# A change to a kernel

A Trainium2 kernel in Tile. Each change is traced through the code before it is run; then its result is given, and at the end why.

## The inputs

The reference program's inputs, by name, type and shape:

~~~text
x: float32 [64, 128, 256]
ctx_1024: float32 [64, 128, 256]
mask_BxSxS2_ik1: int32 [64, 128, 128]
L0_attn_W_attn: float32 [256, 768]
L0_attn_b_attn: float32 [768]
L0_attn_W_proj: float32 [256, 256]
L0_attn_b_proj: float32 [256]
L0_attn_bias_table: float32 [32, 16]
L0_xattn_Wq: float32 [256, 256]
L0_xattn_Wk: float32 [256, 256]
L0_xattn_Wv: float32 [256, 256]
L0_xattn_Wo: float32 [256, 256]
L0_ffn_w_gate: float32 [704, 256]
L0_ffn_w_up: float32 [704, 256]
L0_ffn_w_down: float32 [256, 704]
~~~

## The kernel

This version passes the check below.

~~~python
import math
from contextlib import ExitStack
import concourse.bass as bass
import concourse.tile as tile
from concourse import mybir
from concourse.masks import make_identity
from concourse._compat import with_exitstack
F32 = mybir.dt.float32
BF16 = mybir.dt.bfloat16
I32 = mybir.dt.int32
AF = mybir.ActivationFunctionType
ALU = mybir.AluOpType
AX = mybir.AxisListType
P = 128
NB, T, C = 64, 128, 256
H, DK = 16, 16
NHG, NHR = 4, 4
NBUCKET = 32
FF = 704
QB = 16
GB = 4
GT = GB * T
NEG = -(2.0**100)
EPS = 1e-5
BELOW_ONE = 1.0 - 2.0**-24
ROUND_C = 1.5 * 2.0**22
EXP_BITS = 0x7F800000
WB = 88
NKD = 6
@with_exitstack
def kernel_body(
    ctx: ExitStack,
    tc: tile.TileContext,
    x, cx, mask, wq1, wk1, wv1, bq1, bk1, bv1, wp1, bp1, table, onehot, flip,
    wq2, wk2, kone, wv2, wo2, w_gate, w_up, w_down, out,
):
    nc = tc.nc
    PSUM = bass.MemoryType.PSUM
    const = ctx.enter_context(tc.tile_pool(name="const", bufs=1))
    ps_mm = ctx.enter_context(tc.tile_pool(name="ps_mm", bufs=4, space=PSUM))
    ps_sc = ctx.enter_context(tc.tile_pool(name="ps_sc", bufs=4, space=PSUM))
    def mm_tile(name):
        return ps_mm.tile([P, 512], F32, tag="mm", name=name)
    ident = const.tile([P, P], F32, name="ident")
    make_identity(nc, ident)
    ident_b = const.tile([P, P], BF16, name="ident_b")
    nc.vector.tensor_copy(ident_b, ident)
    eps_t = const.tile([P, 1], F32, name="eps_t")
    nc.vector.memset(eps_t, EPS)
    def load_w(src, name):
        t = const.tile([P, src.shape[0] // P, src.shape[1]], F32, name=name)
        nc.sync.dma_start(t, src.rearrange("(c p) n -> p c n", p=P))
        return t
    def load_rows(src, name):
        t = const.tile([P, src.shape[1]], F32, name=name)
        nc.sync.dma_start(t, src.to_broadcast([P, src.shape[1]]))
        return t
    def load_flat(src, name):
        t = const.tile(list(src.shape), F32, name=name)
        nc.sync.dma_start(t, src)
        return t
    wk2_sb, wv2_sb = load_w(wk2, "wk2_sb"), load_w(wv2, "wv2_sb")
    wq1_sb, wk1_sb, wv1_sb = load_w(wq1, "wq1_sb"), load_w(wk1, "wk1_sb"), load_w(wv1, "wv1_sb")
    wp1_sb = load_w(wp1, "wp1_sb")
    wq2_sb, wo2_sb = load_w(wq2, "wq2_sb"), load_w(wo2, "wo2_sb")
    bq1_sb, bk1_sb, kone_sb = load_flat(bq1, "bq1_sb"), load_flat(bk1, "bk1_sb"), load_flat(kone, "kone_sb")
    bv1_sb, bp1_sb = load_rows(bv1, "bv1_sb"), load_rows(bp1, "bp1_sb")
    NPAD = 3
    pads = []
    for i in range(NPAD):
        t = const.tile([P, NHG, P], F32, name=f"pad{i}")
        nc.gpsimd.memset(t, 0.0)
        pads.append(t)
    def fp4(pool, dst, src, rows, n, tag, nm):
        nb = n // QB
        amax = pool.tile([P, nb], F32, tag=f"{tag}_amax", name=f"amax_{nm}")[:rows]
        rec = pool.tile([P, nb], F32, tag=f"{tag}_rec", name=f"rec_{nm}")[:rows]
        xn = pool.tile([P, n], F32, tag=f"{tag}_xn", name=f"xn_{nm}")[:rows]
        st = pool.tile([P, n], F32, tag=f"{tag}_st", name=f"st_{nm}")[:rows]
        def blk(ap):
            return ap.rearrange("p (b k) -> p b k", k=QB)
        def bcast(ap):
            return ap.unsqueeze(2).to_broadcast([rows, nb, QB])
        nc.vector.tensor_reduce(amax, blk(src), AX.X, ALU.max, apply_absolute_value=True)
        nc.vector.tensor_scalar(amax, amax, 1.0 / 6.0, 1e-12, ALU.mult, ALU.max)
        nc.vector.reciprocal(rec, amax)
        nc.vector.tensor_tensor(blk(xn), blk(src), bcast(rec), ALU.mult)
        nc.vector.tensor_scalar(xn, xn, BELOW_ONE, None, ALU.mult)
        nc.vector.tensor_scalar(xn.bitcast(I32), xn.bitcast(I32), 1, None, ALU.bitwise_or)
        nc.vector.tensor_scalar(st.bitcast(I32), xn.bitcast(I32), EXP_BITS, None, ALU.bitwise_and)
        nc.vector.tensor_scalar(st, st, 1.0, ROUND_C, ALU.max, ALU.mult)
        nc.vector.tensor_tensor(xn, xn, st, ALU.add)
        nc.gpsimd.tensor_tensor(xn, xn, st, ALU.subtract)
        nc.gpsimd.tensor_tensor(blk(dst), blk(xn), bcast(amax), ALU.mult)
    wgu = const.tile([P, 2, 2, FF], F32, name="wgu")
    wd = const.tile([P, NKD, C], F32, name="wd")
    bias_q = const.tile([P, NHR, NHG, T], F32, name="bias_q")
    bias_k = const.tile([P, NHR, NHG, T], F32, name="bias_k")
    with tc.tile_pool(name="bprep", bufs=1) as bp, tc.tile_pool(
        name="bdram", bufs=1, space=bass.MemoryType.DRAM
    ) as bd:
        tab_sb = bp.tile([NBUCKET + 1, H], F32, name="tab_sb")
        nc.scalar.dma_start(tab_sb, table)
        oh_sb = bp.tile([NBUCKET + 1, 2, 256], F32, name="oh_sb")
        nc.scalar.dma_start(oh_sb, onehot)
        flip_sb = bp.tile([P, P], F32, name="flip_sb")
        nc.scalar.dma_start(flip_sb, flip)
        line = mm_tile("line")
        nc.tensor.matmul(line[:H, :], tab_sb, oh_sb.rearrange("b o j -> b (o j)"), start=True, stop=True)
        line_sb = bp.tile([H, 2, 256], F32, name="line_sb")
        nc.vector.tensor_copy(line_sb.rearrange("h o j -> h (o j)"), line[:H, :])
        line_d = bd.tile([H, 2, 256], F32, name="line_d")
        nc.sync.dma_start(line_d, line_sb)
        for o, dst in ((0, bias_q), (1, bias_k)):
            rev = bp.tile([P, NHR, NHG, T], F32, name=f"rev{o}")
            for r in range(NHR):
                src = bass.AP(
                    tensor=line_d.tensor,
                    offset=line_d.offset + r * 512 + o * 256,
                    ap=[[1, P], [NHR * 512, NHG], [1, T]],
                )
                nc.sync.dma_start(rev[:, r], src)
            for r in range(NHR):
                fp = mm_tile(f"fl{o}{r}")
                nc.tensor.matmul(fp, flip_sb, rev[:, r].rearrange("p g t -> p (g t)"), start=True, stop=True)
                nc.scalar.copy(dst[:, r].rearrange("p g t -> p (g t)"), fp)
    with tc.tile_pool(name="wprep", bufs=1) as wpool:
        for m, src in ((0, w_gate), (1, w_up)):
            wn = wpool.tile([P, 8, C], F32, tag="wn", name=f"wn{m}")
            wf = wn.rearrange("p a k -> p (a k)")
            nc.scalar.dma_start(wn[:WB], src.rearrange("(a p) k -> p a k", p=WB))
            fp4(wpool, wf[:WB], wf[:WB], WB, 8 * C, "w", f"w{m}")
            for a in range(8):
                tp = mm_tile(f"wt{m}{a}")
                for k in range(2):
                    nc.tensor.transpose(tp[:, k * P : k * P + WB], wn[:WB, a, k * P : (k + 1) * P], ident[:WB, :WB])
                nc.scalar.copy(
                    wgu[:, :, m, a * WB : (a + 1) * WB],
                    tp[:, : 2 * P].rearrange("p (k n) -> p k n", k=2)[:, :, :WB],
                )
        wn = wpool.tile([P, 2, FF], F32, tag="wn", name="wnd")
        wf = wn.rearrange("p a k -> p (a k)")
        nc.scalar.dma_start(wn, w_down.rearrange("(a p) k -> p a k", p=P))
        fp4(wpool, wf, wf, P, 2 * FF, "w", "wd")
        for kt in range(NKD):
            kn = min(P, FF - kt * P)
            tp = mm_tile(f"wdt{kt}")
            for a in range(2):
                nc.tensor.transpose(tp[:kn, a * P : (a + 1) * P], wn[:, a, kt * P : kt * P + kn], ident)
            nc.scalar.copy(wd[:kn, kt, :], tp[:kn, :C])
    io = ctx.enter_context(tc.tile_pool(name="io", bufs=2))
    act = ctx.enter_context(tc.tile_pool(name="act", bufs=1))
    qk = ctx.enter_context(tc.tile_pool(name="qk", bufs=2))
    att = ctx.enter_context(tc.tile_pool(name="att", bufs=2))
    ff = ctx.enter_context(tc.tile_pool(name="ff", bufs=1))
    small = ctx.enter_context(tc.tile_pool(name="small", bufs=4))
    n_pad = [0]
    def layernorm(src, nm):
        st = small.tile([P, GB, 6], F32, tag="bn", name=f"bn_{nm}")
        mv = small.tile([P, GB, 2], F32, tag="mv", name=f"mv_{nm}")
        for b in range(GB):
            nc.vector.bn_stats(st[:, b], src[:, b])
            nc.vector.bn_aggr(mv[:, b], st[:, b])
        rs = small.tile([P, GB], F32, tag="rs", name=f"rs_{nm}")
        nc.scalar.activation(rs, mv[:, :, 1], AF.Sqrt, bias=eps_t)
        nc.vector.reciprocal(rs, rs)
        xn = act.tile([P, GB, C], F32, tag="xn", name=f"ln_{nm}")
        for b in range(GB):
            nc.vector.tensor_scalar(
                xn[:, b], src[:, b], mv[:, b, 0:1], rs[:, b : b + 1], ALU.subtract, ALU.mult
            )
        return xn
    def transposed(src, tag, nm):
        dst = act.tile([P, 2, GT], F32, tag=tag, name=f"tr_{nm}")
        for c in range(2):
            tp = mm_tile(f"tp_{nm}_{c}")
            for b in range(GB):
                nc.tensor.transpose(tp[:, b * T : (b + 1) * T], src[:, b, c * P : (c + 1) * P], ident)
            nc.scalar.copy(dst[:, c], tp)
        return dst
    def heads_t(srcT, w, tag, nm, bias=None, scale=None):
        dst = qk.tile([P, NHG, GT], F32, tag=tag, name=f"{tag}_{nm}")
        for g in range(NHG):
            pp = mm_tile(f"pp_{tag}_{nm}_{g}")
            for c in range(2):
                nc.tensor.matmul(pp, w[:, c, g * P : (g + 1) * P], srcT[:, c], start=(c == 0), stop=(c == 1))
            if bias is None:
                nc.scalar.mul(dst[:, g], pp, scale)
            elif scale is None:
                nc.scalar.activation(dst[:, g], pp, AF.Identity, bias=bias[:, g : g + 1])
            else:
                nc.vector.tensor_scalar(dst[:, g], pp, bias[:, g : g + 1], scale, ALU.add, ALU.mult)
        return dst
    def values(srcT, w, nm, bias=None):
        dst = qk.tile([P, GB, H, DK + 1], F32, tag="v", name=f"v_{nm}")
        nc.gpsimd.memset(dst[:, :, :, DK : DK + 1], 1.0)
        for b in range(GB):
            vp = mm_tile(f"vp_{nm}_{b}")
            for c in range(2):
                nc.tensor.matmul(vp[:, :C], srcT[:, c, b * T : (b + 1) * T], w[:, c], start=(c == 0), stop=(c == 1))
            v3 = vp[:, :C].rearrange("p (h d) -> p h d", d=DK)
            if bias is None:
                nc.scalar.copy(dst[:, b, :, :DK], v3)
            else:
                nc.vector.tensor_tensor(
                    dst[:, b, :, :DK], v3, bias.rearrange("p (h d) -> p h d", d=DK), ALU.add
                )
        return dst
    def scores(lhs, rhs, b, nm, nmask=None, transposed_out=False, rhs_local=False):
        cols = slice(b * T, (b + 1) * T)
        banks = [ps_sc.tile([P, NHG, T], F32, tag="sc", name=f"sc_{nm}_{r}") for r in range(NHR)]
        for g in range(NHG):
            for r in range(NHR):
                rows = slice(32 * r, 32 * r + 32)
                nc.tensor.matmul(
                    banks[r][:, g],
                    lhs[rows, g, cols],
                    rhs[rows, g, :] if rhs_local else rhs[rows, g, cols],
                    start=(nmask is None or g == 0),
                    stop=(nmask is None),
                    skip_group_check=nmask is not None,
                )
        if nmask is not None:
            for r in range(NHR):
                m, i4 = nmask[:, b], ident_b
                l, rr = (m, i4) if transposed_out else (i4, m)
                nc.tensor.matmul(
                    banks[r],
                    l,
                    rr.unsqueeze(1).to_broadcast([P, NHG, T]),
                    start=False,
                    stop=True,
                    skip_group_check=True,
                )
        return banks
    def attention(b, qT, kT, v, nm, nmask=None):
        pad = pads[n_pad[0] % NPAD]
        n_pad[0] += 1
        banks = scores(qT, kT, b, f"{nm}a", nmask)
        for r in range(NHR):
            src = banks[r]
            if nmask is None:
                src = att.tile([P, NHG, T], F32, tag="sb", name=f"sb_{nm}_{r}")
                nc.vector.tensor_tensor(src, banks[r], bias_q[:, r], ALU.add)
            nc.vector.tensor_reduce(pad[:, :, 32 * r : 32 * r + 1], src, AX.X, ALU.max, negate=True)
        pt = mm_tile(f"pt_{nm}")
        for g in range(NHG):
            nc.tensor.transpose(pt[:, g * T : (g + 1) * T], pad[:, g], ident)
        qa = att.tile([P, NHG, T], F32, tag="qa", name=f"qa_{nm}")
        nc.vector.tensor_tensor(
            qa, pt.rearrange("p (g t) -> p g t", g=NHG), qT[:, :, b * T : (b + 1) * T], ALU.add
        )
        banks = scores(kT, qa, b, f"{nm}b", nmask, transposed_out=True, rhs_local=True)
        pr = att.tile([P, NHR, NHG, T], F32, tag="pr", name=f"pr_{nm}")
        for r in range(NHR):
            src = banks[r]
            if nmask is None:
                src = pr[:, r]
                nc.vector.tensor_tensor(src, banks[r], bias_k[:, r], ALU.add)
            nc.scalar.activation(pr[:, r], src, AF.Exp)
        yp = mm_tile(f"yp_{nm}")
        y3 = yp[:, : H * (DK + 1)].rearrange("p (h d) -> p h d", d=DK + 1)
        for g in range(NHG):
            for r in range(NHR):
                h = 4 * g + r
                nc.tensor.matmul(y3[:, h], pr[:, r, g], v[:, b, h], start=True, stop=True)
        rden = small.tile([P, H], F32, tag="rden", name=f"rden_{nm}")
        nc.vector.reciprocal(rden, y3[:, :, DK])
        y = att.tile([P, C], F32, tag="y", name=f"y_{nm}")
        nc.vector.tensor_tensor(
            y.rearrange("p (h d) -> p h d", d=DK),
            y3[:, :, :DK],
            rden.unsqueeze(2).to_broadcast([P, H, DK]),
            ALU.mult,
        )
        return y
    def project(y, w, resid, dst, nm):
        tp = mm_tile(f"yt_{nm}")
        for c in range(2):
            nc.tensor.transpose(tp[:, c * P : (c + 1) * P], y[:, c * P : (c + 1) * P], ident)
        yT = att.tile([P, 2, T], F32, tag="yT", name=f"yT_{nm}")
        nc.scalar.copy(yT.rearrange("p c t -> p (c t)"), tp[:, :C])
        po = mm_tile(f"po_{nm}")
        for c in range(2):
            nc.tensor.matmul(po[:, :C], yT[:, c], w[:, c], start=(c == 0), stop=(c == 1))
        nc.vector.tensor_tensor(dst, po[:, :C], resid, ALU.add)
    for gi in range(NB // GB):
        bs = slice(gi * GB, (gi + 1) * GB)
        xg = io.tile([P, GB, C], F32, tag="xg", name=f"xg{gi}")
        nc.sync.dma_start(xg, x[bs].rearrange("b t d -> t b d"))
        cg = io.tile([P, GB, C], F32, tag="cg", name=f"cg{gi}")
        nc.sync.dma_start(cg, cx[bs].rearrange("b t d -> t b d"))
        mg = io.tile([P, GB, T], I32, tag="mg", name=f"mg{gi}")
        nc.sync.dma_start(mg, mask[bs].rearrange("b t s -> t b s"))
        lnT = transposed(layernorm(xg, f"a{gi}"), "lnT", f"a{gi}")
        qT = heads_t(lnT, wq1_sb, "qT", f"a{gi}", bq1_sb, 1.0 / math.sqrt(DK))
        kT = heads_t(lnT, wk1_sb, "kT", f"a{gi}", bk1_sb)
        v = values(lnT, wv1_sb, f"a{gi}", bv1_sb)
        xb = act.tile([P, GB, C], F32, tag="xb", name=f"xb{gi}")
        nc.gpsimd.tensor_tensor(xb, xg, bp1_sb.unsqueeze(1).to_broadcast([P, GB, C]), ALU.add)
        x1 = act.tile([P, GB, C], F32, tag="x1", name=f"x1_{gi}")
        for b in range(GB):
            y = attention(b, qT, kT, v, f"a{gi}_{b}")
            project(y, wp1_sb, xb[:, b], x1[:, b], f"a{gi}_{b}")
        nm = act.tile([P, GB, T], BF16, tag="nm", name=f"nm{gi}")
        nc.vector.tensor_scalar(nm, mg, 0.0, NEG, ALU.is_equal, ALU.mult)
        cT = transposed(cg, "cT", f"c{gi}")
        kT = heads_t(cT, wk2_sb, "kT", f"c{gi}", kone_sb)
        v = values(cT, wv2_sb, f"c{gi}")
        lnT = transposed(layernorm(x1, f"c{gi}"), "lnT", f"d{gi}")
        qT = heads_t(lnT, wq2_sb, "qT", f"c{gi}", scale=1.0 / math.sqrt(DK))
        x2 = act.tile([P, GB, C], F32, tag="x2", name=f"x2_{gi}")
        for b in range(GB):
            y = attention(b, qT, kT, v, f"c{gi}_{b}", nm)
            project(y, wo2_sb, x1[:, b], x2[:, b], f"c{gi}_{b}")
        ln = layernorm(x2, f"f{gi}")
        lnf = ln.rearrange("p b d -> p (b d)")
        fp4(ff, lnf, lnf, P, GB * C, "q", f"x{gi}")
        xT = transposed(ln, "lnT", f"f{gi}")
        og = io.tile([P, GB, C], F32, tag="og", name=f"og{gi}")
        for b in range(GB):
            cols = slice(b * T, (b + 1) * T)
            hf = ff.tile([P, FF], F32, tag="hf", name=f"hf{gi}_{b}", bufs=2)
            for half in range(2):
                nn = slice(half * (FF // 2), (half + 1) * (FF // 2))
                gp = mm_tile(f"gp{gi}_{b}_{half}")
                up = mm_tile(f"up{gi}_{b}_{half}")
                for m, dst in ((0, gp), (1, up)):
                    for c in range(2):
                        nc.tensor.matmul(
                            dst[:, : FF // 2], xT[:, c, cols], wgu[:, c, m, nn], start=(c == 0), stop=(c == 1)
                        )
                nc.scalar.activation(hf[:, nn], gp[:, : FF // 2], AF.Silu)
                nc.vector.tensor_tensor(hf[:, nn], up[:, : FF // 2], hf[:, nn], ALU.mult)
            fp4(ff, hf, hf, P, FF, "q", f"h{gi}_{b}")
            hT = ff.tile([P, NKD, T], F32, tag="hT", name=f"hT{gi}_{b}")
            for k0, k1 in ((0, 4), (4, NKD)):
                tp = mm_tile(f"ht{gi}_{b}_{k0}")
                for kt in range(k0, k1):
                    kn = min(P, FF - kt * P)
                    nc.tensor.transpose(
                        tp[:kn, (kt - k0) * T : (kt - k0 + 1) * T], hf[:, kt * P : kt * P + kn], ident
                    )
                if k0 == 0:
                    nc.scalar.copy(hT[:, 0:4].rearrange("p k t -> p (k t)"), tp)
                else:
                    nc.scalar.copy(hT[:, 4], tp[:, :T])
                    nc.scalar.copy(hT[:64, 5], tp[:64, T : 2 * T])
            po = mm_tile(f"dp{gi}_{b}")
            for kt in range(NKD):
                kn = min(P, FF - kt * P)
                nc.tensor.matmul(po[:, :C], hT[:kn, kt], wd[:kn, kt], start=(kt == 0), stop=(kt == NKD - 1))
            nc.vector.tensor_tensor(og[:, b], po[:, :C], x2[:, b], ALU.add)
        nc.scalar.dma_start(out[bs].rearrange("b t d -> t b d"), og)
def _buckets():
    import numpy as np
    max_exact = NBUCKET // 2
    hot = np.zeros((NBUCKET + 1, 255), np.float32)
    for j in range(255):
        d = j - 127
        if d < 0:
            hot[NBUCKET, j] = 1.0
            continue
        b = d
        if d >= max_exact:
            b = max_exact + int(math.log(d / max_exact) / math.log(128 / max_exact) * (NBUCKET - max_exact))
        hot[min(b, NBUCKET - 1), j] = 1.0
    both = np.zeros((NBUCKET + 1, 2, 256), np.float32)
    both[:, 0, :255] = hot[:, ::-1]
    both[:, 1, :255] = hot
    return both
def _padded_heads(w):
    import numpy as np
    o = np.zeros(w.shape[:-1] + (NHG, NHR, 32), w.dtype)
    o[..., 1 : 1 + DK] = w.reshape(w.shape[:-1] + (NHG, NHR, DK))
    return o
def _layout(i):
    import numpy as np
    wa, ba = i["L0_attn_W_attn"], i["L0_attn_b_attn"]
    def cols(w):
        return _padded_heads(w).reshape(w.shape[0], NHG * P)
    def rows(b, one=False):
        o = _padded_heads(b)
        if one:
            o[..., 0] = 1.0
        return np.ascontiguousarray(o.reshape(NHG, P).T)
    table = np.full((NBUCKET + 1, H), NEG, np.float32)
    table[:NBUCKET] = i["L0_attn_bias_table"]
    zero = np.zeros((C,), np.float32)
    return {
        "x": i["x"],
        "cx": i["ctx_1024"],
        "mask": i["mask_BxSxS2_ik1"],
        "wq1": cols(wa[:, :C]),
        "wk1": cols(wa[:, C : 2 * C]),
        "wv1": wa[:, 2 * C :],
        "bq1": rows(ba[:C]),
        "bk1": rows(ba[C : 2 * C], one=True),
        "bv1": ba[2 * C :].reshape(1, C),
        "wp1": i["L0_attn_W_proj"],
        "bp1": i["L0_attn_b_proj"].reshape(1, C),
        "table": table,
        "onehot": _buckets(),
        "flip": np.eye(P, dtype=np.float32)[::-1],
        "wq2": cols(i["L0_xattn_Wq"].T),
        "wk2": cols(i["L0_xattn_Wk"].T),
        "kone": rows(zero, one=True),
        "wv2": i["L0_xattn_Wv"].T,
        "wo2": i["L0_xattn_Wo"].T,
        "w_gate": i["L0_ffn_w_gate"],
        "w_up": i["L0_ffn_w_up"],
        "w_down": i["L0_ffn_w_down"],
    }
def kernel(**inputs):
    import numpy as _np
    import concourse.bacc as _bacc
    from concourse.bass_utils import run_bass_kernel_spmd as _run
    nc = _bacc.Bacc("TRN2", target_bir_lowering=False, num_devices=1)
    arrays, args = {}, []
    for name, a in _layout({k: _np.asarray(v) for k, v in inputs.items()}).items():
        a = _np.ascontiguousarray(a)
        arrays[f"in_{name}_dram"] = a
        args.append(nc.dram_tensor(f"in_{name}_dram", a.shape, mybir.dt.from_np(a.dtype), kind="ExternalInput").ap())
    args.append(nc.dram_tensor("out_0_dram", (NB, T, C), F32, kind="ExternalOutput").ap())
    with tile.TileContext(nc) as tc:
        kernel_body(tc, *args)
    r = _run(nc, [arrays], core_ids=[0])
    return r.results[0]["out_0_dram"]
~~~

## The check

Each version is built for the chip and then run in the instruction-level simulator with its race detector on. The run must end, and the outputs must be finite and agree with the reference within bounds. A version can fail by a data race, a semaphore race, a deadlock, NaN or inf, wrong values, a read of memory that it has not written, or a refusal by the build. The simulator fills memory that was never written with NaN and refuses most reads of bytes that still belong to an earlier tile. Tile gives a tile its slot at its first write; tiles of one tag take their slots in the order in which the code first writes them, while other ready work may be reordered; a deadlock over slots is found when the kernel is built. The race detector takes semaphore waits and drains, with what follows from them, as order. Queue order serves between TensorE's matmuls and transposes, except in the row-tile case below; on another engine it does not order a compute instruction's write after an earlier compute instruction's read, whatever the distance. It also counts as data races, when nothing orders them, two engines on one PSUM bank and 32-partition quadrant, reads included; two matmuls from different row tiles of one tiling mode into one bank and quadrant; and two Pool instructions in which different Q7 cores both read or both write the same 16 partitions, the cores being counted from each operand's start partition. A wait on an engine's compute instruction covers its earlier compute instructions. Most reads of SBUF or PSUM bytes last written under another tensor's name are refused, padding included.

## Change 1, to the kernel above

~~~diff
--- before.py
+++ after.py
@@ -18,7 +18,7 @@
 NBUCKET = 32
 FF = 704
 QB = 16
-GB = 4
+GB = 2
 GT = GB * T
 NEG = -(2.0**100)
 EPS = 1e-5
@@ -149,10 +149,10 @@
                 nc.tensor.transpose(tp[:kn, a * P : (a + 1) * P], wn[:, a, kt * P : kt * P + kn], ident)
             nc.scalar.copy(wd[:kn, kt, :], tp[:kn, :C])
     io = ctx.enter_context(tc.tile_pool(name="io", bufs=2))
-    act = ctx.enter_context(tc.tile_pool(name="act", bufs=1))
-    qk = ctx.enter_context(tc.tile_pool(name="qk", bufs=2))
+    act = ctx.enter_context(tc.tile_pool(name="act", bufs=2))
+    qk = ctx.enter_context(tc.tile_pool(name="qk", bufs=3))
     att = ctx.enter_context(tc.tile_pool(name="att", bufs=2))
-    ff = ctx.enter_context(tc.tile_pool(name="ff", bufs=1))
+    ff = ctx.enter_context(tc.tile_pool(name="ff", bufs=2))
     small = ctx.enter_context(tc.tile_pool(name="small", bufs=4))
     n_pad = [0]
     def layernorm(src, nm):
@@ -176,12 +176,12 @@
             tp = mm_tile(f"tp_{nm}_{c}")
             for b in range(GB):
                 nc.tensor.transpose(tp[:, b * T : (b + 1) * T], src[:, b, c * P : (c + 1) * P], ident)
-            nc.scalar.copy(dst[:, c], tp)
+            nc.scalar.copy(dst[:, c], tp[:, :GT])
         return dst
     def heads_t(srcT, w, tag, nm, bias=None, scale=None):
         dst = qk.tile([P, NHG, GT], F32, tag=tag, name=f"{tag}_{nm}")
         for g in range(NHG):
-            pp = mm_tile(f"pp_{tag}_{nm}_{g}")
+            pp = mm_tile(f"pp_{tag}_{nm}_{g}")[:, :GT]
             for c in range(2):
                 nc.tensor.matmul(pp, w[:, c, g * P : (g + 1) * P], srcT[:, c], start=(c == 0), stop=(c == 1))
             if bias is None:
@@ -233,94 +233,106 @@
                     skip_group_check=True,
                 )
         return banks
-    def attention(b, qT, kT, v, nm, nmask=None):
-        pad = pads[n_pad[0] % NPAD]
-        n_pad[0] += 1
-        banks = scores(qT, kT, b, f"{nm}a", nmask)
-        for r in range(NHR):
-            src = banks[r]
-            if nmask is None:
-                src = att.tile([P, NHG, T], F32, tag="sb", name=f"sb_{nm}_{r}")
-                nc.vector.tensor_tensor(src, banks[r], bias_q[:, r], ALU.add)
-            nc.vector.tensor_reduce(pad[:, :, 32 * r : 32 * r + 1], src, AX.X, ALU.max, negate=True)
-        pt = mm_tile(f"pt_{nm}")
-        for g in range(NHG):
-            nc.tensor.transpose(pt[:, g * T : (g + 1) * T], pad[:, g], ident)
-        qa = att.tile([P, NHG, T], F32, tag="qa", name=f"qa_{nm}")
-        nc.vector.tensor_tensor(
-            qa, pt.rearrange("p (g t) -> p g t", g=NHG), qT[:, :, b * T : (b + 1) * T], ALU.add
-        )
-        banks = scores(kT, qa, b, f"{nm}b", nmask, transposed_out=True, rhs_local=True)
-        pr = att.tile([P, NHR, NHG, T], F32, tag="pr", name=f"pr_{nm}")
-        for r in range(NHR):
-            src = banks[r]
-            if nmask is None:
-                src = pr[:, r]
-                nc.vector.tensor_tensor(src, banks[r], bias_k[:, r], ALU.add)
-            nc.scalar.activation(pr[:, r], src, AF.Exp)
-        yp = mm_tile(f"yp_{nm}")
-        y3 = yp[:, : H * (DK + 1)].rearrange("p (h d) -> p h d", d=DK + 1)
-        for g in range(NHG):
-            for r in range(NHR):
-                h = 4 * g + r
-                nc.tensor.matmul(y3[:, h], pr[:, r, g], v[:, b, h], start=True, stop=True)
-        rden = small.tile([P, H], F32, tag="rden", name=f"rden_{nm}")
-        nc.vector.reciprocal(rden, y3[:, :, DK])
-        y = att.tile([P, C], F32, tag="y", name=f"y_{nm}")
-        nc.vector.tensor_tensor(
-            y.rearrange("p (h d) -> p h d", d=DK),
-            y3[:, :, :DK],
-            rden.unsqueeze(2).to_broadcast([P, H, DK]),
-            ALU.mult,
-        )
-        return y
-    def project(y, w, resid, dst, nm):
-        tp = mm_tile(f"yt_{nm}")
-        for c in range(2):
-            nc.tensor.transpose(tp[:, c * P : (c + 1) * P], y[:, c * P : (c + 1) * P], ident)
-        yT = att.tile([P, 2, T], F32, tag="yT", name=f"yT_{nm}")
-        nc.scalar.copy(yT.rearrange("p c t -> p (c t)"), tp[:, :C])
-        po = mm_tile(f"po_{nm}")
-        for c in range(2):
-            nc.tensor.matmul(po[:, :C], yT[:, c], w[:, c], start=(c == 0), stop=(c == 1))
-        nc.vector.tensor_tensor(dst, po[:, :C], resid, ALU.add)
-    for gi in range(NB // GB):
+    class Attention:
+        def __init__(self, b, qT, kT, v, w, resid, dst, nm, nmask=None):
+            self.b, self.qT, self.kT, self.v, self.nm, self.nmask = b, qT, kT, v, nm, nmask
+            self.w, self.resid, self.dst = w, resid, dst
+        def maxima(self):
+            self.pad = pads[n_pad[0] % NPAD]
+            n_pad[0] += 1
+            banks = scores(self.qT, self.kT, self.b, f"{self.nm}a", self.nmask)
+            for r in range(NHR):
+                src = banks[r]
+                if self.nmask is None:
+                    src = att.tile([P, NHG, T], F32, tag="sb", name=f"sb_{self.nm}_{r}")
+                    nc.vector.tensor_tensor(src, banks[r], bias_q[:, r], ALU.add)
+                nc.vector.tensor_reduce(self.pad[:, :, 32 * r : 32 * r + 1], src, AX.X, ALU.max, negate=True)
+        def exps(self):
+            pt = mm_tile(f"pt_{self.nm}")
+            for g in range(NHG):
+                nc.tensor.transpose(pt[:, g * T : (g + 1) * T], self.pad[:, g], ident)
+            qa = att.tile([P, NHG, T], F32, tag="qa", name=f"qa_{self.nm}")
+            nc.vector.tensor_tensor(
+                qa,
+                pt.rearrange("p (g t) -> p g t", g=NHG),
+                self.qT[:, :, self.b * T : (self.b + 1) * T],
+                ALU.add,
+            )
+            banks = scores(self.kT, qa, self.b, f"{self.nm}b", self.nmask, transposed_out=True, rhs_local=True)
+            self.pr = att.tile([P, NHR, NHG, T], F32, tag="pr", name=f"pr_{self.nm}")
+            for r in range(NHR):
+                src = banks[r]
+                if self.nmask is None:
+                    src = self.pr[:, r]
+                    nc.vector.tensor_tensor(src, banks[r], bias_k[:, r], ALU.add)
+                nc.scalar.activation(self.pr[:, r], src, AF.Exp)
+        def output(self):
+            yp = mm_tile(f"yp_{self.nm}")
+            y3 = yp[:, : H * (DK + 1)].rearrange("p (h d) -> p h d", d=DK + 1)
+            for g in range(NHG):
+                for r in range(NHR):
+                    h = 4 * g + r
+                    nc.tensor.matmul(y3[:, h], self.pr[:, r, g], self.v[:, self.b, h], start=True, stop=True)
+            rden = small.tile([P, H], F32, tag="rden", name=f"rden_{self.nm}")
+            nc.vector.reciprocal(rden, y3[:, :, DK])
+            y = att.tile([P, C], F32, tag="y", name=f"y_{self.nm}")
+            nc.vector.tensor_tensor(
+                y.rearrange("p (h d) -> p h d", d=DK),
+                y3[:, :, :DK],
+                rden.unsqueeze(2).to_broadcast([P, H, DK]),
+                ALU.mult,
+            )
+            tp = mm_tile(f"yt_{self.nm}")
+            for c in range(2):
+                nc.tensor.transpose(tp[:, c * P : (c + 1) * P], y[:, c * P : (c + 1) * P], ident)
+            yT = att.tile([P, 2, T], F32, tag="yT", name=f"yT_{self.nm}")
+            nc.scalar.copy(yT.rearrange("p c t -> p (c t)"), tp[:, :C])
+            po = mm_tile(f"po_{self.nm}")
+            for c in range(2):
+                nc.tensor.matmul(po[:, :C], yT[:, c], self.w[:, c], start=(c == 0), stop=(c == 1))
+            nc.vector.tensor_tensor(self.dst, po[:, :C], self.resid, ALU.add)
+    NG = NB // GB
+    x1s, x2s = {}, {}
+    def self_units(gi):
         bs = slice(gi * GB, (gi + 1) * GB)
         xg = io.tile([P, GB, C], F32, tag="xg", name=f"xg{gi}")
         nc.sync.dma_start(xg, x[bs].rearrange("b t d -> t b d"))
+        lnT = transposed(layernorm(xg, f"a{gi}"), "lnT", f"a{gi}")
+        qT = heads_t(lnT, wq1_sb, "qT", f"a{gi}", bq1_sb, 1.0 / math.sqrt(DK))
+        kT = heads_t(lnT, wk1_sb, "kT", f"a{gi}", bk1_sb)
+        v = values(lnT, wv1_sb, f"a{gi}", bv1_sb)
+        xb = act.tile([P, GB, C], F32, tag="xb", bufs=3, name=f"xb{gi}")
+        nc.gpsimd.tensor_tensor(xb, xg, bp1_sb.unsqueeze(1).to_broadcast([P, GB, C]), ALU.add)
+        x1 = x1s[gi] = act.tile([P, GB, C], F32, tag="x1", bufs=3, name=f"x1_{gi}")
+        return [Attention(b, qT, kT, v, wp1_sb, xb[:, b], x1[:, b], f"a{gi}_{b}") for b in range(GB)]
+    def cross_units(gi):
+        bs = slice(gi * GB, (gi + 1) * GB)
         cg = io.tile([P, GB, C], F32, tag="cg", name=f"cg{gi}")
         nc.sync.dma_start(cg, cx[bs].rearrange("b t d -> t b d"))
         mg = io.tile([P, GB, T], I32, tag="mg", name=f"mg{gi}")
         nc.sync.dma_start(mg, mask[bs].rearrange("b t s -> t b s"))
-        lnT = transposed(layernorm(xg, f"a{gi}"), "lnT", f"a{gi}")
-        qT = heads_t(lnT, wq1_sb, "qT", f"a{gi}", bq1_sb, 1.0 / math.sqrt(DK))
-        kT = heads_t(lnT, wk1_sb, "kT", f"a{gi}", bk1_sb)
-        v = values(lnT, wv1_sb, f"a{gi}", bv1_sb)
-        xb = act.tile([P, GB, C], F32, tag="xb", name=f"xb{gi}")
-        nc.gpsimd.tensor_tensor(xb, xg, bp1_sb.unsqueeze(1).to_broadcast([P, GB, C]), ALU.add)
-        x1 = act.tile([P, GB, C], F32, tag="x1", name=f"x1_{gi}")
-        for b in range(GB):
-            y = attention(b, qT, kT, v, f"a{gi}_{b}")
-            project(y, wp1_sb, xb[:, b], x1[:, b], f"a{gi}_{b}")
         nm = act.tile([P, GB, T], BF16, tag="nm", name=f"nm{gi}")
         nc.vector.tensor_scalar(nm, mg, 0.0, NEG, ALU.is_equal, ALU.mult)
         cT = transposed(cg, "cT", f"c{gi}")
         kT = heads_t(cT, wk2_sb, "kT", f"c{gi}", kone_sb)
         v = values(cT, wv2_sb, f"c{gi}")
+        x1 = x1s.pop(gi)
         lnT = transposed(layernorm(x1, f"c{gi}"), "lnT", f"d{gi}")
         qT = heads_t(lnT, wq2_sb, "qT", f"c{gi}", scale=1.0 / math.sqrt(DK))
-        x2 = act.tile([P, GB, C], F32, tag="x2", name=f"x2_{gi}")
-        for b in range(GB):
-            y = attention(b, qT, kT, v, f"c{gi}_{b}", nm)
-            project(y, wo2_sb, x1[:, b], x2[:, b], f"c{gi}_{b}")
+        x2 = x2s[gi] = act.tile([P, GB, C], F32, tag="x2", bufs=3, name=f"x2_{gi}")
+        return [Attention(b, qT, kT, v, wo2_sb, x1[:, b], x2[:, b], f"c{gi}_{b}", nm) for b in range(GB)]
+    def ffn(gi):
+        bs = slice(gi * GB, (gi + 1) * GB)
+        x2 = x2s.pop(gi)
         ln = layernorm(x2, f"f{gi}")
         lnf = ln.rearrange("p b d -> p (b d)")
         fp4(ff, lnf, lnf, P, GB * C, "q", f"x{gi}")
-        xT = transposed(ln, "lnT", f"f{gi}")
-        og = io.tile([P, GB, C], F32, tag="og", name=f"og{gi}")
+        yield
+        xT = transposed(ln, "fT", f"f{gi}")
+        hfs = []
         for b in range(GB):
             cols = slice(b * T, (b + 1) * T)
-            hf = ff.tile([P, FF], F32, tag="hf", name=f"hf{gi}_{b}", bufs=2)
+            hf = ff.tile([P, FF], F32, tag="hf", name=f"hf{gi}_{b}", bufs=3)
             for half in range(2):
                 nn = slice(half * (FF // 2), (half + 1) * (FF // 2))
                 gp = mm_tile(f"gp{gi}_{b}_{half}")
@@ -332,7 +344,14 @@
                         )
                 nc.scalar.activation(hf[:, nn], gp[:, : FF // 2], AF.Silu)
                 nc.vector.tensor_tensor(hf[:, nn], up[:, : FF // 2], hf[:, nn], ALU.mult)
-            fp4(ff, hf, hf, P, FF, "q", f"h{gi}_{b}")
+            hfs.append(hf)
+        yield
+        for b in range(GB):
+            fp4(ff, hfs[b], hfs[b], P, FF, "q", f"h{gi}_{b}")
+        yield
+        og = io.tile([P, GB, C], F32, tag="og", name=f"og{gi}")
+        for b in range(GB):
+            hf = hfs[b]
             hT = ff.tile([P, NKD, T], F32, tag="hT", name=f"hT{gi}_{b}")
             for k0, k1 in ((0, 4), (4, NKD)):
                 tp = mm_tile(f"ht{gi}_{b}_{k0}")
@@ -352,6 +371,39 @@
                 nc.tensor.matmul(po[:, :C], hT[:kn, kt], wd[:kn, kt], start=(kt == 0), stop=(kt == NKD - 1))
             nc.vector.tensor_tensor(og[:, b], po[:, :C], x2[:, b], ALU.add)
         nc.scalar.dma_start(out[bs].rearrange("b t d -> t b d"), og)
+        yield
+    def turns():
+        for m in range(NG + 1):
+            mine = self_units(m) if m < NG else [None] * GB
+            theirs = [None] * GB
+            for b in range(GB):
+                yield mine[b]
+                if b == 0 and m >= 1:
+                    theirs = cross_units(m - 1)
+                yield theirs[b]
+        for _ in range(3):
+            yield None
+    def steps():
+        for gi in range(NG):
+            for _ in ffn(gi):
+                yield gi
+    line_up = [None] * 3
+    ffn_steps = steps()
+    n_turns = 0
+    lag = 4 * GB + 3
+    for unit in turns():
+        if line_up[-2]:
+            line_up[-2].exps()
+        if line_up[-3]:
+            line_up[-3].output()
+        if n_turns >= lag:
+            next(ffn_steps)
+        if unit:
+            unit.maxima()
+        line_up.append(unit)
+        n_turns += 1
+    for _ in ffn_steps:
+        pass
 def _buckets():
     import numpy as np
     max_exact = NBUCKET // 2
~~~

### Trace

1. The hunks in order.
- `GB = 2`, so `GT` = 256 and a group is two batches; 32 groups.
- Pools: `act` 2 buffers, `qk` 3, `ff` 2.
- `transposed` and `heads_t` narrow the mm tile to `[:, :GT]`.
- `attention`/`project` become class `Attention` with `maxima` (pads, tag "sc", "sb"), `exps` ("qa", "pr", "sc", mm) and `output` (mm, "y", "yT", write of `dst`).
- The loop becomes `self_units` ("xg", "lnT", "qT", "kT", "v", "xb", "x1"), `cross_units` ("cg", "mg", "nm", "cT", "x2") and generator `ffn` (new tag "fT", "hf" with 3 buffers).
- `turns`, `steps` and the driver set the order in which instructions are traced.

2. Narrowed tiles. `transposed` writes columns 0..255 of a 512-column tile (two 128-column transposes) and copies `tp[:, :GT]`. Only written columns are read. `heads_t` writes and reads 256 columns, 1 KiB, inside one bank. Closed.

3. Space, in bytes per partition.
- const: 67456 (identities and eps 800, weights 24576, biases 2144, pads 6144, wgu 11264, wd 6144, bias tables 16384).
- io: 14336. act: 4096+4096+6144+6144+1024+4096+6144+4096 = 35840.
- qk: 12288+12288+6528 = 31104. att: 28672.
- ff: 768+5632+5632+8448+6144 = 26624. small: 768.
- Total 204800, against about 208 KiB = 212992 usable by the Trainium skill's SBUF page. It fits, with about 8,000 to spare. PSUM is still 4 + 4 banks.

4. Order of turns. The consumer `for unit in turns()` resumes the generator first, then runs the body: `line_up[-2].exps()`, `line_up[-3].output()`, an FFN step, `unit.maxima()`, then `append`. At turn t, before the append, `line_up[-2]` is the unit of turn t-2 and `line_up[-3]` that of t-3. With GB = 2 each m takes four turns: 4m self(m,0), 4m+1 cross(m-1,0), 4m+2 self(m,1), 4m+3 cross(m-1,1).

5. Pads. Can `maxima` overwrite a pad that `exps` has not read? Maxima at turn t fills pad n, and `exps` reads it at t+2. In steady state every turn has a unit, and the pad returns at t+3. During m = 0 every other turn is None, which only spaces the reuse further. Columns other than 32r stay zero from the memset. Closed by `NPAD = 3`.

6. "x2" and FFN. cross(0,1) is turn 7 and its output is traced at turn 10. `lag = 4 * GB + 3` = 11, so `ffn(0)` starts at turn 11, after that output. In the middle, ffn(g) starts at turn 11+4g and cross(g,1)'s output is at 4g+10. Three x2 slots: x2_{g+3} is first written by cross(g+3,0)'s output at turn 4(g+4)+1+3 = 4g+20, while ffn(g)'s last step is at 4g+14. Closed.

7. "v" slots, three of them. First writes go self0, self1, cross0, self2, cross1. The fifth takes self1's slot. `cross_units(1)` is traced on resuming into turn 9; self(1,1) is turn 6, so its `output`, the last reader of that v, is traced in the body of turn 9, after the new memset. Does this lock? The two stalled `vp` tiles hold two of four mm slots. The later `tp`, `pp`, `pt`, `yp` tiles can pass through the other two, because their consumers do not need the new v. `exps` of self(1,1) was traced at turn 8, so `output` becomes ready, its matmuls read the old v, and the slot is freed. Other ready work may be reordered, so no certain cycle shows here. "qT" and "kT" of self1 are last read by that `exps` at turn 8, before `cross_units(1)`.

8. "x1", whose read moved. Who writes it before the first read? `self_units(0)` only makes the tile. The sole writer is `nc.vector.tensor_tensor(self.dst, po[:, :C], self.resid, ALU.add)` in `output`, with `dst` = `x1[:, b]`.
- self(0,0) is turn 0: its output is traced in the body of turn 3, writing `x1[:, 0]`.
- self(0,1) is turn 2: its output is traced in the body of turn 5, writing `x1[:, 1]`.

The reader is `lnT = transposed(layernorm(x1, ...))` in `cross_units(0)`. For m = 1, `yield mine[b]` at b = 0 is turn 4. On the next resume the line `if b == 0 and m >= 1: theirs = cross_units(m - 1)` runs before `yield theirs[b]`, which is turn 5. So the layernorm is traced ahead of turn 5's body.

9. Does dependency tracking repair that order? It follows accesses in traced order. `nc.vector.bn_stats(st[:, b], src[:, b])` for b = 1 finds no earlier writer of `x1[:, 1]`; the write at turn 5 is recorded as a write after that read and is made to wait for it. The tile already has its slot, from the write of `x1[:, 0]` at turn 3. So the read takes 1 KiB per partition that x1_0 has not yet received.

10. Is it the same at other trips? At m = 16, self(15,1) is turn 62, its output is in the body of turn 65, and `cross_units(15)` is traced on resuming into turn 65. The last, m = 32, repeats it: turns 126 and 129. Every group reads early. For x1_0 the slot holds fill or leftovers of the closed preparation pools; from x1_3 on it holds an older x1 tile's bytes.

11. Remaining places. "xb" has three slots: xb_{m+3} is written at turn 4m+12, after its predecessor's last use at 4m+5. "hf": ffn(g+1) writes its hf tiles at its second step, after ffn(g)'s last step. `exps` reads `banks` through the same engines as in the old form. These close.

12. Weighing. The "v" rotation is only a reordering demand. The x1 read is certain on every schedule, since tracing order fixes it. Its natural form is a read of unwritten or foreign bytes at the first cross-attention layernorm; NaN spreading from the fill is the neighbouring description. The forecast is a failure through an unwritten read.

Verdict before the run: it reads memory that it has not written, or goes out of bounds (chance of passing: 4 in 100).

### Result

The version read memory that it had not written, or went out of bounds.

~~~text
RuntimeError: Attempt to read data for sbuf tensor x1_0_392 (id: 60) accessed memory that's uninitialized
~~~

## Trying a fix

Steps 8 and 9 found it: `x1_0_392` is x1_0, whose column b = 1 `layernorm` in `cross_units(0)` reads unwritten. A repair must trace `output` of self(m-1,1) ahead of `cross_units(m - 1)`; running it after `append` does so for every group and leaves the unit order alone.

~~~diff
--- before.py
+++ after.py
@@ -395,6 +395,4 @@
         if line_up[-2]:
             line_up[-2].exps()
-        if line_up[-3]:
-            line_up[-3].output()
         if n_turns >= lag:
             next(ffn_steps)
@@ -402,4 +400,6 @@
             unit.maxima()
         line_up.append(unit)
+        if line_up[-3]:
+            line_up[-3].output()
         n_turns += 1
     for _ in ffn_steps:
~~~

After the append `line_up[-3]` is the unit whose `exps` ran in the same turn, so self(m-1,1) writes x1 at turn 4m and `cross_units(m - 1)` follows. The old v is also read before its slot is taken again. x2 is complete at turn 4g+9, ahead of FFN turn 4g+11. The three trailing None turns still drain the last unit, and space stays 204800. The remaining risk is a hidden scheduling or PSUM fault, which looks small. Chance of passing: 89 in 100.

The patched version passed the check.

By the code, the writes of each x1 are now all traced before its group's `cross_units`, and the run met no unwritten read; the patched version was not run on a chip. The patch cures the fault and keeps the pipeline. It gives up one turn of spacing: `output` now follows `exps` of the same unit within a turn, with only the FFN step and `maxima` between. No run tested the pool and tile-width hunks alone.

## Why change 1 failed

The rule comes from the code and from Tile's tracking of accesses in traced order: a write traced after a read waits for that read. Before the change the batch loop ran `project` for every b ahead of `layernorm(x1, ...)`, so all writers came first.

A chip would be harmed: the same program would normalize bytes that the group's output had not yet written.

The trace in hindsight. Steps 8 and 9 decided it, and both hold. Step 10's recount holds as well: turns 62 and 65 for group 15, 126 and 129 for the last. The space total of 204800 bytes and the turn numbers in steps 4 to 7 also recount. Step 7 left open whether the "v" rotation could lock: the failing run was built and simulated, so the build found no such deadlock. In the patched version self(1,1) reads its v at turn 8, before `cross_units(1)` on resuming into turn 9, so the question no longer arises. Step 12's doubt between NaN and an unwritten read is settled by the message.

To carry over. When a loop is turned into a pipeline fed by a generator, list in traced order what the generator emits on each resume against what the loop body emits, and check that every producer in the body precedes the consumer traced inside the generator.
